# Two graph convolution layers followed by two masked multi-head attention layers

A Trainium2 kernel in raw Bass, and a series of changes to it. Each change is traced through the code, then its result is given.

`graph_phase` runs two graph layers and leaves their result in DRAM as `x_mid`; `attention_phase` then runs sixteen jobs, one per batch for each of two attention layers. A job walks 64 units of one head and one query tile: PE forms scores, VectorE masks them and takes the row minimum, ScalarE exponentiates, and PE transposes the probabilities and multiplies them by the values. Blocks from the tables EARLY, MID and NEXT share the bank `g_ps` and weave in the projections and output of the job and its neighbours, with matmul operands split into high and low parts. Pool handles most of the normalization and most of the sums in the three `xe` buffers, and the sync queue loads and stores them. Every engine has its own program, and counting semaphores such as `g_free`, `hn_done`, `pt_done` and `epi_done` order them.

## The inputs

The reference program's inputs, by name, type and shape:

~~~text
x: float32 [8, 1024, 256]
adj: float32 [1024, 1024]
L0_gnn_weight: float32 [256, 256]
L0_gnn_bias: float32 [256]
L1_gnn_weight: float32 [256, 256]
L1_gnn_bias: float32 [256]
L2_gnn_w_qkv: float32 [256, 768]
L2_gnn_w_proj: float32 [256, 256]
L2_gnn_b_proj: float32 [256]
L2_gnn_ln_gamma: float32 [256]
L2_gnn_ln_beta: float32 [256]
L3_gnn_Wq: float32 [256, 256]
L3_gnn_bq: float32 [256]
L3_gnn_Wk: float32 [256, 256]
L3_gnn_bk: float32 [256]
L3_gnn_Wv: float32 [256, 256]
L3_gnn_bv: float32 [256]
L3_gnn_Wo: float32 [256, 256]
L3_gnn_bo: float32 [256]
~~~

## The kernel

This version passes the check below. Parts that the changes do not touch are left out, as marked.

~~~python
from contextlib import ExitStack
import concourse.bass as bass
from concourse import mybir
F32 = mybir.dt.float32
F32R = mybir.dt.float32r
ALU = mybir.AluOpType
ACT = mybir.ActivationFunctionType
AX_X = mybir.AxisListType.X
P = 128
EPS = 1e-5
HEADS = 8
BIG = 3.0e38
def wait_apart(eng, begun, sem, value):
    value = value if isinstance(value, int) else eng.to_reg(value)
    eng.wait_ge(begun, 1)
    eng.wait_ge(sem, value)
def make_identity(nc, pool, ident, made):
    nc.gpsimd.memset(ident[:], 0.0).then_inc(made, 1)
    pool.wait_ge(made, 1)
    nc.gpsimd.affine_select(out=ident[:], in_=ident[:], compare_op=ALU.not_equal, fill=1.0, base=0,
                            pattern=[[-1, P]], channel_multiplier=1).then_inc(made, 1)
def graph_phase(nc, a, x_mid, mask):
    B, N, D = a["x"].shape
    NT, DC = N // P, D // P
    HALF = N // 2
    HT = HALF // P
    SLOTS = 4
    ROUNDS = B // SLOTS
    YG = 2 * DC
    with ExitStack() as ctx:
        def sb(name, shape, dt=F32):
            return ctx.enter_context(nc.sbuf_tensor("g_" + name, shape, dt))
        def sem(name):
            return ctx.enter_context(nc.semaphore("g_" + name))
# ... lines 35 to 58 left out
        ps = [ctx.enter_context(nc.psum_tensor(f"g_ps{i}", [P, 512], F32)) for i in range(8)]
# ... lines 60 to 86 left out
        AT = 2 * NT
        def job_of(m):
            return m % 4 // 2, 2 * (m // 4) + m % 2, m % 2
        def x_rows(dram, batch):
            return dram[batch].rearrange("(t p) d -> p t d", p=P)
# ... lines 92 to 112 left out
        def _(pe):
# ... lines 114 to 124 left out
            def split_product(out, stat, mov, first, final):
                (s_hi, s_lo), (m_hi, m_lo) = stat, mov
                mm(out, s_hi, m_hi, start=first, stop=False)
                mm(out, s_hi, m_lo, start=False, stop=False)
                return mm(out, s_lo, m_hi, start=False, stop=final)
            def y_group(job, g, s):
                nh, c = g // DC, g % DC
                pe.wait_ge(y_free, 4 * job + g + 1)
                for m in range(NT):
                    stat = (h_hi[s][:, m, c * P:(c + 1) * P], h_lo[s][:, m, c * P:(c + 1) * P])
                    mov = (adjT_hi[:, m, nh * HALF:(nh + 1) * HALF], adjT_lo[:, m, nh * HALF:(nh + 1) * HALF])
                    last = split_product(y_ps[g][:], stat, mov, m == 0, m == NT - 1)
                last.then_inc(y_mm, 1)
            def w_blocks(job, layer, qs):
                for q in qs:
                    pe.wait_ge(y_free, 4 * job + DC * (q // 2 + 1) + 4)
                    pe.wait_ge(w_free, 4 * job + q + 1)
                    for i in range(2):
                        t = 2 * q + i
                        for c in range(DC):
                            stat = (yT_hi[:, c, t * P:(t + 1) * P], yT_lo[:, c, t * P:(t + 1) * P])
                            mov = (w_hi[:, layer, c, :], w_lo[:, layer, c, :])
                            last = split_product(w_ps[q][:, i * D:(i + 1) * D], stat, mov, c == 0, c == DC - 1)
                    last.then_inc(w_mm, 1)
            pe.wait_ge(at_free, AT)
            pe.wait_ge(w_split, 1)
            with pe.Fori(0, ROUNDS) as rnd:
                for m in range(8):
                    job = 8 * rnd + m
                    layer, _, s = job_of(m)
                    pe.wait_ge(h_done, job + 1)
                    y_group(job, 0, s)
                    if m > 0:
# ... lines 158 to 164 left out
        def _(act):
            for n in range(AT):
                m, nh = n % NT, n // NT
                act.wait_ge(at_mm, n + 1)
                nc.scalar.activation(adjT_hi[:, m, nh * HALF:(nh + 1) * HALF], ps[n % 8][:], ACT.Copy).then_inc(at_hi, 1)
            act.wait_ge(w_in, 64)
            nc.scalar.activation(w_hi[:], w_raw[:], ACT.Copy).then_inc(w_hi_done, 1)
# ... lines 172 to 175 left out
            with act.Fori(0, 8 * ROUNDS) as job:
                for g in range(YG):
                    nh, c = g // DC, g % DC
                    act.wait_ge(y_mm, 4 * job + g + 1)
                    nc.scalar.activation(yT_hi[:, c, nh * HALF:(nh + 1) * HALF], y_ps[g][:], ACT.Copy).then_inc(y_hi_done, 1)
        @block.gpsimd
        def _(pool):
            make_identity(nc, pool, ident, made)
            nc.gpsimd.memset(half_neg[:], -0.5).then_inc(made, 1)
            pool.wait_ge(made, 3)
            chain = 0
            for job in range(8 * ROUNDS):
                layer, s, _ = job_of(job % 8)
                pool.wait_ge(mv_done, job + 1)
                nc.gpsimd.tensor_scalar(var_eps[:], mv[:, :, 1], EPS, None, ALU.add).then_inc(ln_chain, 1)
                pool.wait_ge(ln_chain, chain + 1)
                nc.gpsimd.tensor_tensor(rstd[:], var_eps[:], half_neg[:], op=ALU.pow).then_inc(ln_chain, 1)
                if layer:
                    pool.wait_ge(ln_chain, chain + 2)
                    nc.gpsimd.tensor_tensor(rstd[:], rstd[:], deg_is[:], op=ALU.mult).then_inc(ln_chain, 1)
                chain += 2 + layer
                if job == 1:
# ... lines 198 to 202 left out
                    pool.wait_ge(r_chain, 3)
                    nc.gpsimd.tensor_tensor(deg_is[:], deg_is[:], deg_pos[:], op=ALU.mult).then_inc(r_chain, 1)
                    pool.wait_ge(r_chain, 4)
                pool.wait_ge(hn_done, job + 1)
                if job == 0:
                    pool.wait_ge(w_in, 64)
                nc.gpsimd.tensor_tensor(x_sb[s][:], x_sb[s][:],
                                        bias[:, layer:layer + 1, :].to_broadcast([P, NT, D]), op=ALU.add).then_inc(xb_done, 1)
        @block.vector
        def _(dve):
            def rstd_steps(job):
                return 2 * (job + 1) + 2 * (job // 4) + max(0, job % 4 - 1)
            def ln_stats(job):
                layer, s, _ = job_of(job % 8)
                if layer == 0:
                    dve.wait_ge(x_in[s], 16 * (job // 8 + 1))
                else:
                    dve.wait_ge(w_free, 4 * job)
                for t in range(NT):
                    nc.vector.bn_stats(stats[:, t, :], x_sb[s][:, t, :]).then_inc(stat_done, 1)
                dve.wait_ge(stat_done, 8 * job + 8)
                for t in range(NT):
                    last = nc.vector.bn_aggr(mv[:, t, :], stats[:, t, :])
                last.then_inc(mv_done, 1)
            def norm_split(job):
                _, s, b = job_of(job % 8)
                dve.wait_ge(ln_chain, rstd_steps(job))
                for t in range(NT):
                    last = nc.vector.tensor_scalar(hn[:, t, :], x_sb[s][:, t, :], mv[:, t, 0:1], rstd[:, t:t + 1],
                                                   ALU.subtract, ALU.mult)
                last.then_inc(hn_done, 1)
                dve.wait_ge(hn_done, job + 1)
                for th in range(2):
                    part = slice(th * HT, (th + 1) * HT)
# ... lines 237 to 244 left out
            def y_lo(job, g):
                nh, c = g // DC, g % DC
                dve.wait_ge(y_hi_done, 4 * job + g + 1)
                cols = slice(nh * HALF, (nh + 1) * HALF)
                nc.vector.tensor_tensor(yT_lo[:, c, cols], y_ps[g][:], yT_hi[:, c, cols].bitcast(F32),
                                        op=ALU.subtract).then_inc(y_free, 1)
            def add_out(job, qs):
                layer, s, _ = job_of(job % 8)
                dve.wait_ge(xb_done, job + 1)
                for q in qs:
                    dve.wait_ge(w_mm, 4 * job + q + 1)
                    for i in range(2):
                        t = 2 * q + i
                        last = nc.vector.scalar_tensor_tensor(
                            out=x_sb[s][:, t, :], in0=w_ps[q][:, i * D:(i + 1) * D],
                            scalar=deg_is[:, t:t + 1] if layer else 1.0, in1=x_sb[s][:, t, :],
                            op0=ALU.mult, op1=ALU.add)
                    last.then_inc(w_free, 1)
            ln_stats(0)
            norm_split(0)
            for n in range(AT):
# ... lines 266 to 268 left out
                nc.vector.tensor_tensor(adjT_lo[:, m, cols], ps[n % 8][:], adjT_hi[:, m, cols].bitcast(F32),
                                        op=ALU.subtract).then_inc(at_free, 1)
            dve.wait_ge(w_hi_done, 1)
            nc.vector.tensor_tensor(w_lo[:], w_raw[:], w_hi[:].bitcast(F32), op=ALU.subtract).then_inc(w_split, 1)
            for t in range(NT):
                nc.vector.memset(spare[:, t:t + 1], 0.0).then_inc(y_free if t < 4 else w_free, 1)
            jobs = 8 * ROUNDS
            for job in range(jobs):
# ... lines 277 to 289 left out
                if job == 1:
                    dve.wait_ge(deg_done, NT)
                    for t in range(NT):
                        nc.vector.tensor_scalar(mask[:, t, :], mask[:, t, :], 0.0, BIG, ALU.is_equal, ALU.mult).then_inc(mask_done, 1)
            dve.wait_ge(mask_done, NT)
UNITS = 64
EARLY = [(9, ("norm", 3)), (10, ("turn", 0)), (12, ("out", 0)), (13, ("turn", 1)), (15, ("out", 1)),
         (16, ("turn", 2)), (18, ("out", 2)), (19, ("turn", 3)), (21, ("out", 3))]
MID = [(17, ("qk", 1, 0, 0)), (20, ("qk", 1, 1, 0)), (22, ("qk", 1, 0, 1)), (23, ("qk", 1, 1, 1)),
       (25, ("norm", 0)), (42, ("norm", 1)), (57, ("norm", 2))]
NEXT = [(38, ("h", 0, 0)), (39, ("h", 0, 1)), (40, ("h", 1, 0)), (41, ("h", 1, 1)),
        (43, ("v", 0)), (45, ("v", 1)), (46, ("v", 2)), (48, ("v", 3)),
        (50, ("qk", 0, 0, 0)), (52, ("qk", 0, 1, 0)), (54, ("qk", 0, 0, 1)), (55, ("qk", 0, 1, 1))]
LN_STEP = 24
PER_JOB = len(EARLY) + len(MID) + len(NEXT)
def blocks_of(first, core, more):
    table = sorted((EARLY if not first else []) + (MID if core else []) + (NEXT if more else []))
    skip = len(EARLY) if first else 0
    return {step: (skip + i, what) for i, (step, what) in enumerate(table)}
def scalar_halves(table):
    return {u for u in range(UNITS)
            if (table[u][1][0] in ("v", "norm", "out") if u in table else u % 4 == 3)}
def attention_phase(nc, a, x_mid, x_mid2, out, mask):
    B, N, D = a["x"].shape
    NT, DC = N // P, D // P
    HD = D // HEADS
    HALF = N // 2
    HT = HALF // P
    JOBS = 2 * B
    SCALE = float(HD) ** -0.5
    GH = P // HD
    RING = 4
    XE = 3
    with ExitStack() as ctx:
        def sb(name, shape, dt=F32):
            return ctx.enter_context(nc.sbuf_tensor("t_" + name, shape, dt))
        def sem(name):
            return ctx.enter_context(nc.semaphore("t_" + name))
        def pb(name, width):
            return ctx.enter_context(nc.psum_tensor("t_" + name, [P, width], F32))
# ... lines 330 to 345 left out
        T = [sb(f"T{i}", [P, N]) for i in range(RING)]
        PT = sb("PT", [P, NT, NT, P])
# ... lines 348 to 391 left out
        pt_done = [sem(f"pt_done{i}") for i in range(2)]
        av_done = sem("av_done")
        ot_done = sem("ot_done")
        rinv_done = sem("rinv_done")
        xe_in = [sem(f"xe_in{i}") for i in range(4)]
        v_moved = sem("v_moved")
        xe_biased = sem("xe_biased")
        x_stored = sem("x_stored")
        stat2_done = sem("stat2_done")
        mv2_done = sem("mv2_done")
        var2_done = sem("var2_done")
        rstd2_done = sem("rstd2_done")
        proj_added = sem("proj_added")
        centered = sem("centered")
        ln2_chain = sem("ln2_chain")
        epi_done = sem("epi_done")
        mask_in = [sem(f"mask_in{t}") for t in range(NT)]
        mask3_done = sem("mask3_done")
        block = ctx.enter_context(nc.Block())
        FIRST_BLOCKS = len(NEXT)
        def block_at(job, k):
            return PER_JOB * job + FIRST_BLOCKS - len(EARLY) + k
        def jobs(eng, body):
            body(0, 0, None, 0)
            with eng.Fori(1, B - 1) as job:
                body(job, 0, 0, 0)
            body(B - 1, 0, 0, 1)
            body(B, 1, 0, 1)
            with eng.Fori(B + 1, JOBS - 1) as job:
                body(job, 1, 1, 1)
            body(JOBS - 1, 1, 1, None)
        def tail_block(k):
            return block_at(JOBS, k) - len(NEXT)
        def raw_weights(layer):
            width = DC * 4 * D
            return PT[:].rearrange("p a b c -> p (a b c)")[:, layer * width:(layer + 1) * width]\
                .rearrange("p (c o) -> p c o", c=DC)
        def pt_of(u, half):
            qt, keys = u % NT, slice(half * HT, (half + 1) * HT)
            return PT[:, qt, keys, :] if u // NT % 2 == 0 else PT[:, keys, qt, :]
        def x_of(layer, batch):
            return (x_mid, x_mid2)[layer][batch]
        @block.sync
        def _(sp):
            sp.dma_start(xa[:], x_of(0, 0).rearrange("(t p) d -> p t d", p=P)).then_inc(xa_in, 16)
            raw = [raw_weights(i) for i in range(2)]
            sp.dma_start(raw[0][:, :, 0:3 * D], a["L2_gnn_w_qkv"].rearrange("(c p) o -> p c o", p=P)).then_inc(raw_in[0], 16)
# ... lines 439 to 448 left out
            def load_head(job, h, slot_free, staged):
                s, rows = h % 2, slice((h % GH) * HD, (h % GH + 1) * HD)
                if slot_free is not None:
                    wait_apart(sp, raw_in[0], s_done, slot_free)
                if staged is not None:
                    sp.wait_ge(g_free, staged)
                for part in range(4):
                    dst = slice(part * HD, (part + 1) * HD)
                    sp.dma_start(q4[s][dst, :].bitcast(F32), (st_hi, st_lo)[part // 2][0][rows, :].bitcast(F32)).then_inc(head_in[s], 16)
                    sp.dma_start(k4[s][dst, :].bitcast(F32), (st_hi, st_lo)[part % 2][1][rows, :].bitcast(F32)).then_inc(head_in[s], 16)
            def load_xe(job, layer, p):
                batch = job - B * layer
                sp.dma_start(xe[p % XE][:], x_of(layer, batch)[2 * p * P:2 * (p + 1) * P, :]
                             .rearrange("(t p) d -> p t d", p=P)).then_inc(xe_in[p], 16)
            def store(job, layer, p, n):
                batch = job - B * layer
                if layer == 0:
                    wait_apart(sp, raw_in[0], epi_done, 4 * job + p + 3)
                else:
                    wait_apart(sp, raw_in[0], g_free, n + 1)
                sp.dma_start((x_mid2, out)[layer][batch, 2 * p * P:2 * (p + 1) * P, :]
                             .rearrange("(t p) d -> p t d", p=P), xe[p % XE][:]).then_inc(x_stored, 16)
            def after_store(job, p):
                wait_apart(sp, raw_in[0], x_stored, 16 * (4 * job + p + 1))
            def body(job, layer, before, after):
                table = blocks_of(before is None, True, after is not None)
                at = {what: block_at(job, k) for k, what in table.values()}
                if before is not None:
                    for p in range(XE):
                        load_xe(job - 1, before, p)
                if after is not None:
                    wait_apart(sp, raw_in[0], v_moved, job + 1)
                    sp.dma_start(xa[:], x_of(after, job + 1 - B * after).rearrange("(t p) d -> p t d", p=P)).then_inc(xa_in, 16)
                load_head(job, 2, UNITS * job + 8, None)
                if before is not None:
                    store(job - 1, before, 0, at[("out", 0)])
                load_head(job, 3, UNITS * job + 16, None)
                if before is not None:
                    after_store(job - 1, 0)
                    load_xe(job - 1, before, 3)
                    store(job - 1, before, 1, at[("out", 1)])
                    store(job - 1, before, 2, at[("out", 2)])
                load_head(job, 4, UNITS * job + 8 * 3, at[("qk", 1, 1, 1)] + 1)
                if before is not None:
                    store(job - 1, before, 3, at[("out", 3)])
                for h in range(5, HEADS):
                    load_head(job, h, UNITS * job + 8 * (h - 1), None)
                if before is not None:
                    after_store(job - 1, 3)
                if after is not None:
                    load_head(job + 1, 0, UNITS * job + 56, at[("qk", 0, 1, 1)] + 1)
                    load_head(job + 1, 1, UNITS * job + 64, None)
# ... lines 501 to 514 left out
        def _(pe):
            mm = nc.tensor.matmul
            def split_product(dst, stat, mov, first, final):
                (s_hi, s_lo), (m_hi, m_lo) = stat, mov
                mm(dst, s_hi, m_hi, start=first, stop=False)
                mm(dst, s_hi, m_lo, start=False, stop=False)
                return mm(dst, s_lo, m_hi, start=False, stop=final)
            def scores(job, u, wait):
                job, u = (job + 1, u - UNITS) if u >= UNITS else (job, u)
                h, qt = u // NT, u % NT
                if qt == 0:
                    pe.wait_ge(head_in[h % 2], 128 * (4 * job + h // 2 + 1))
                if wait is not None:
                    pe.wait_ge(t_done, wait)
                for half in range(2):
                    cols = slice(half * HALF, (half + 1) * HALF)
# ... lines 531 to 533 left out
            def transposes(job, u):
                pe.wait_ge(p_done, UNITS * job + u + 1)
                for half in range(2):
                    pe.wait_ge(pt_done[half], UNITS * job + u + 1)
                    for i in range(HT):
                        kt = half * HT + i
                        last = nc.tensor.transpose(pt_ps[half][:, i * P:(i + 1) * P],
                                                   T[u % RING][:, kt * P:(kt + 1) * P], ident[:])
                    last.then_inc(tr_done[half], 1)
            def values(job, u):
                h, kt = u // NT - 1 if u >= NT else HEADS - 1, u % NT
                if kt % HT == 0:
                    pe.wait_ge(pt_done[kt // HT], UNITS * job + u - kt + 1)
                if kt == 0 and h == HEADS // 2:
                    pe.wait_ge(v_moved, job + 1)
                if kt == 0 and h % 2 == 0 and not (isinstance(job, int) and job == 0 and h == 0):
                    pe.wait_ge(ot_done, 4 * job + h // 2)
                for j in range(HT):
                    probs = PT[:, j:NT:HT, kt, :] if h % 2 == 0 else PT[:, kt, j:NT:HT, :]
# ... lines 553 to 555 left out
            def one_block(n, what, layer, job_of_h):
                if not (isinstance(n, int) and n == 0):
                    pe.wait_ge(g_free, n)
                kind = what[0]
                if kind == "norm":
# ... lines 561 to 563 left out
                    for i in range(4):
                        t, c = 2 * what[1] + i // DC, i % DC
                        last = nc.tensor.transpose(g_ps[:, i * P:(i + 1) * P], o_sb[:, t, c * P:(c + 1) * P], ident[:])
                elif kind == "out":
                    for i in range(2):
                        for c in range(DC):
                            at = slice((DC * i + c) * P, (DC * i + c + 1) * P)
                            cols = slice(3 * D, 4 * D)
                            last = split_product(g_ps[:, i * D:(i + 1) * D], (oT_hi[:, at], oT_lo[:, at]),
                                                 (w_hi[layer][:, c, cols], w_lo[layer][:, c, cols]), c == 0, c == DC - 1)
                elif kind == "h":
                    c, nh = what[1:]
                    pe.wait_ge(hn_done, 4 * job_of_h + 2 * nh + 2)
                    for i in range(HT):
                        last = nc.tensor.transpose(g_ps[:, i * P:(i + 1) * P],
                                                   xa[:, nh * HT + i, c * P:(c + 1) * P], ident[:])
                elif kind == "qk":
                    g, w, nh = what[1:]
                    cols, toks = slice(w * D + g * P, w * D + (g + 1) * P), slice(nh * HALF, (nh + 1) * HALF)
                    for c in range(DC):
                        last = split_product(g_ps[:], (w_hi[layer][:, c, cols], w_lo[layer][:, c, cols]),
                                             (hT_hi[:, c, toks], hT_lo[:, c, toks]), c == 0, c == DC - 1)
                else:
                    cols = slice(2 * D, 3 * D)
                    for i in range(2):
# ... lines 589 to 592 left out
                last.then_inc(g_mm, 1)
            def body(job, layer, before, after):
                table = blocks_of(before is None, True, after is not None)
                for u in range(UNITS):
                    if u + 2 < UNITS or after is not None:
                        scores(job, u + 2, UNITS * job + u + 1)
                    if u in table:
                        k, what = table[u]
                        lay = before if (u, what) in EARLY else after if (u, what) in NEXT else layer
                        if what[0] == "norm":
                            pe.wait_ge(ot_done, 4 * job + what[1] + 1 if what[1] < 3 else 4 * job)
                        one_block(block_at(job, k), what, lay, job + 1)
                    if u >= NT or before is not None:
                        values(job, u)
                    transposes(job, u)
            pe.wait_ge(made, 3)
            for n, (_, what) in enumerate(NEXT):
                if n == 4:
                    pe.wait_ge(w_split, 1)
                one_block(n, what, 0, 0)
            pe.wait_ge(w_split, 2)
            scores(0, 0, None)
            scores(0, 1, None)
# ... lines 616 to 618 left out
            for k, what in blocks_of(False, False, False).values():
                if what[0] == "norm":
                    pe.wait_ge(ot_done, 4 * JOBS)
                one_block(tail_block(k), what, 1, None)
        @block.scalar
        def _(act):
            copy = nc.scalar.activation
            def hi_part(n, what, layer, job):
                kind = what[0]
                if kind == "h":
                    c, nh = what[1:]
                    act.wait_ge(g_mm, n + 1)
                    copy(hT_hi[:, c, nh * HALF:(nh + 1) * HALF], g_ps[:], ACT.Relu).then_inc(h_hi_done, 1)
                elif kind == "qk":
                    g, w, nh = what[1:]
                    if not (g == 0 and isinstance(job, int) and job == 0):
                        for s in range(2):
                            act.wait_ge(head_in[s], 128 * (4 * job + 2 * g))
                    act.wait_ge(g_mm, n + 1)
                    copy(st_hi[w][:, nh * HALF:(nh + 1) * HALF], g_ps[:], ACT.Identity,
                         bias=b_qk[:, layer, w, g:g + 1]).then_inc(qk_hi_done, 1)
                elif kind == "turn":
                    act.wait_ge(g_mm, n + 1)
                    copy(oT_hi[:], g_ps[:], ACT.Copy).then_inc(oT_hi_done, 1)
            def exp(job, u):
                job, u = (job + 1, u - UNITS) if u >= UNITS else (job, u)
                act.wait_ge(t_done, UNITS * job + u + 1)
                nc.scalar.activation(T[u % RING][:], T[u % RING][:], ACT.Exp, bias=low[:, u % RING:u % RING + 1],
                                     scale=-1.0, accum_out=rsum[:, u:u + 1]).then_inc(p_done, 1)
            def copy_pt(job, u, half):
                act.wait_ge(tr_done[half], UNITS * job + u + 1)
                copy(pt_of(u, half),
                     pt_ps[half][:].rearrange("p (k q) -> p k q", k=HT), ACT.Copy).then_inc(pt_done[half], 1)
            def copy_ot(after):
                act.wait_ge(av_done, after)
                copy(ot_sb[:], ot_ps[:], ACT.Copy).then_inc(ot_done, 1)
            def weights_hi(layer):
                act.wait_ge(raw_in[layer], (32, 64)[layer])
                raw = raw_weights(layer)
                copy(w_hi[layer][:, :, 0:D], raw[:, :, 0:D], ACT.Copy, scale=-SCALE).then_inc(w_hi_done, 1)
                copy(w_hi[layer][:, :, D:], raw[:, :, D:], ACT.Copy).then_inc(w_hi_done, 1)
            weights_hi(0)
            act.wait_ge(bias_done, 2)
            for n, (_, what) in enumerate(NEXT):
                hi_part(n, what, 0, 0)
                if n == 3:
                    weights_hi(1)
            exp(0, 0)
            def body(job, layer, before, after):
                table = blocks_of(before is None, True, after is not None)
                for u in range(UNITS):
                    if u + 1 < UNITS or after is not None:
                        exp(job, u + 1)
                    if u % (2 * NT) == NT - 1 and (u >= NT or before is not None):
                        copy_ot(UNITS * job + u + 1 - NT)
                    if u in table:
                        k, what = table[u]
                        in_next = (u, what) in NEXT
                        hi_part(block_at(job, k), what, after if in_next else layer, job + 1 if in_next else job)
                    copy_pt(job, u, 0)
                    if u in scalar_halves(table):
                        copy_pt(job, u, 1)
            jobs(act, body)
            copy_ot(UNITS * JOBS)
            for k, what in blocks_of(False, False, False).values():
                hi_part(tail_block(k), what, 1, None)
        @block.vector
        def _(dve):
            def masked(job, u, layer):
                job, u = (job + 1, u - UNITS) if u >= UNITS else (job, u)
                qt = u % NT
                if layer == 1 and isinstance(job, int) and job == B:
                    dve.wait_ge(mask3_done, qt + 1)
                wait_apart(dve, made, s_done, UNITS * job + u + 1)
                nc.vector.tensor_tensor_reduce(out=T[u % RING][:], in0=s_ps[u % 2][:], in1=mask[:, qt, :],
                                               scale=1.0, scalar=3.4e38, op0=ALU.add, op1=ALU.min,
                                               accum_out=low[:, u % RING:u % RING + 1]).then_inc(t_done, 1)
            def finish_block(n, what, layer, job):
                kind = what[0]
                if kind == "h":
                    c, nh = what[1:]
                    cols = slice(nh * HALF, (nh + 1) * HALF)
                    dve.wait_ge(h_hi_done, 4 * job + 2 * c + nh + 1)
                    nc.vector.scalar_tensor_tensor(out=hT_lo[:, c, cols], in0=g_ps[:], scalar=0.0,
                                                   in1=hT_hi[:, c, cols].bitcast(F32),
                                                   op0=ALU.max, op1=ALU.subtract).then_inc(g_free, 1)
                elif kind == "qk":
                    g, w, nh = what[1:]
                    cols = slice(nh * HALF, (nh + 1) * HALF)
                    dve.wait_ge(qk_hi_done, 8 * job + 4 * g + 2 * nh + w + 1)
                    nc.vector.scalar_tensor_tensor(out=st_lo[w][:, cols], in0=g_ps[:], scalar=b_qk[:, layer, w, g:g + 1],
                                                   in1=st_hi[w][:, cols].bitcast(F32),
                                                   op0=ALU.add, op1=ALU.subtract).then_inc(g_free, 1)
                elif kind == "v":
                    tiles = slice(2 * what[1], 2 * what[1] + 2)
# ... lines 714 to 723 left out
                elif kind == "norm":
# ... lines 725 to 729 left out
                    nc.vector.tensor_tensor(
                        o_sb[:, :, 2 * pr * HD:(2 * pr + 2) * HD].rearrange("p t (h d) -> p h t d", h=2),
                        g_ps[:].rearrange("p (h t d) -> p h t d", h=2, t=NT),
                        rinv[:, cols].rearrange("p (h t o) -> p h t o", h=2, o=1).to_broadcast([P, 2, NT, HD]),
                        op=ALU.mult).then_inc(g_free, 1)
                elif kind == "turn":
                    dve.wait_ge(oT_hi_done, 4 * job + what[1] + 1)
                    nc.vector.tensor_tensor(oT_lo[:], g_ps[:], oT_hi[:].bitcast(F32), op=ALU.subtract).then_inc(g_free, 1)
                elif layer == 0:
                    p = what[1]
# ... lines 740 to 742 left out
                    nc.vector.tensor_tensor(proj[b][:], g_ps[:].rearrange("p (t d) -> p t d", t=2),
                                            b_out[0][:].to_broadcast([P, 2, D]), op=ALU.add).then_inc(g_free, 1)
                    dve.wait_ge(g_free, n + 1)
                    for i in range(2):
                        nc.vector.bn_stats(stats2[b][:, i, :], proj[b][:, i, :]).then_inc(stat2_done, 1)
                    wait_apart(dve, made, stat2_done, 8 * job + 2 * p + 2)
                    for i in range(2):
                        last = nc.vector.bn_aggr(mv2[b][:, i, :], stats2[b][:, i, :])
                    last.then_inc(mv2_done, 1)
                else:
                    p = what[1]
                    dve.wait_ge(xe_biased, 4 * job + p + 1)
                    dve.wait_ge(g_mm, n + 1)
                    nc.vector.tensor_tensor(xe[p % XE][:], g_ps[:].rearrange("p (t d) -> p t d", t=2),
                                            xe[p % XE][:], op=ALU.add).then_inc(g_free, 1)
            def copy_pt(job, u):
                dve.wait_ge(tr_done[1], UNITS * job + u + 1)
                nc.vector.tensor_copy(pt_of(u, 1),
                                      pt_ps[1][:].rearrange("p (k q) -> p k q", k=HT)).then_inc(pt_done[1], 1)
            def ln_stats(job, t):
                if t == 0:
                    dve.wait_ge(xa_in, 16 * job + 16)
                nc.vector.bn_stats(stats[:, t, :], xa[:, t, :]).then_inc(stat_done, 1)
            def ln_mean(job):
                wait_apart(dve, made, stat_done, 8 * job + 8)
                for t in range(NT):
                    last = nc.vector.bn_aggr(mv[:, t, :], stats[:, t, :])
                last.then_inc(mv_done, 1)
            def weights_lo(layer):
                raw = raw_weights(layer)
                dve.wait_ge(w_hi_done, 2 * layer + 2)
                nc.vector.scalar_tensor_tensor(out=w_lo[layer][:, :, 0:D], in0=raw[:, :, 0:D], scalar=-SCALE,
                                               in1=w_hi[layer][:, :, 0:D].bitcast(F32), op0=ALU.mult, op1=ALU.subtract)
                nc.vector.tensor_tensor(w_lo[layer][:, :, D:], raw[:, :, D:], w_hi[layer][:, :, D:].bitcast(F32),
                                        op=ALU.subtract).then_inc(w_split, 1)
            for t in range(NT):
                ln_stats(0, t)
            ln_mean(0)
            weights_lo(0)
            wait_apart(dve, made, ln_chain, 2)
            for t in range(NT):
                last = nc.vector.tensor_scalar(xa[:, t, :], xa[:, t, :], mv[:, t, 0:1], rstd[:, t:t + 1],
                                               ALU.subtract, ALU.mult)
                if t % 2 == 1:
                    last.then_inc(hn_done, 1)
            dve.wait_ge(bias_done, 2)
            for n, (_, what) in enumerate(NEXT):
                finish_block(n, what, 0, 0)
                if n == 7:
                    weights_lo(1)
            for half in range(2):
                nc.vector.memset(spare[:, half:half + 1], 0.0).then_inc(pt_done[half], 1)
            masked(0, 0, 0)
            masked(0, 1, 0)
            def body(job, layer, before, after):
                table = blocks_of(before is None, True, after is not None)
                for u in range(UNITS):
                    if u + 2 < UNITS or after is not None:
                        masked(job, u + 2, layer if u + 2 < UNITS else after)
                    if u in table:
                        k, what = table[u]
                        early, in_next = (u, what) in EARLY, (u, what) in NEXT
                        finish_block(block_at(job, k), what, before if early else after if in_next else layer,
                                     job - 1 if early else job + 1 if in_next else job)
                    if u not in scalar_halves(table):
                        copy_pt(job, u)
                    if after is not None:
                        if LN_STEP <= u < LN_STEP + NT:
                            ln_stats(job + 1, u - LN_STEP)
                        if u == LN_STEP + NT:
                            ln_mean(job + 1)
# ... lines 814 to 817 left out
        def _(pool):
            make_identity(nc, pool, ident, made)
            nc.gpsimd.memset(half_neg[:], -0.5).then_inc(made, 1)
            nc.gpsimd.memset(b_qk[:, 0], 0.0).then_inc(bias_done, 1)
            pool.wait_ge(bias_in, 144)
            nc.gpsimd.tensor_scalar(b_qk[:, 1, 0, :], b_qk[:, 1, 0, :], -SCALE, None, ALU.mult).then_inc(bias_done, 1)
            pool.wait_ge(made, 3)
            def row_scale(job):
                wait_apart(pool, made, mv_done, job + 1)
                nc.gpsimd.tensor_scalar(var_eps[:], mv[:, :, 1], EPS, None, ALU.add).then_inc(ln_chain, 1)
                pool.wait_ge(ln_chain, 2 * job + 1)
                nc.gpsimd.tensor_tensor(rstd[:], var_eps[:], half_neg[:], op=ALU.pow).then_inc(ln_chain, 1)
            def move_v(job):
                wait_apart(pool, made, g_free, FIRST_BLOCKS if isinstance(job, int) and job == 0 else block_at(job, 0))
                if not (isinstance(job, int) and job == 0):
                    wait_apart(pool, made, av_done, UNITS * job)
                nc.gpsimd.tensor_copy(v_sb[:, :, P:2 * P], xa[:, :, 0:P]).then_inc(v_moved, 1)
            def bias_xe(job, layer, p):
                pool.wait_ge(xe_in[p], 16 * (job + 1))
                nc.gpsimd.tensor_tensor(xe[p % XE][:], xe[p % XE][:], (beta, b_out[1])[layer][:].to_broadcast([P, 2, D]),
                                        op=ALU.add).then_inc(xe_biased, 1)
            def add_ln(job, p):
                b = p % 2
                wait_apart(pool, made, mv2_done, 4 * job + p + 1)
                nc.gpsimd.tensor_scalar(var2[:], mv2[b][:, :, 1], EPS, None, ALU.add).then_inc(var2_done, 1)
                pool.wait_ge(xe_biased, 4 * job + p + 1)
                nc.gpsimd.tensor_tensor(xe[p % XE][:], xe[p % XE][:], proj[b][:], op=ALU.add).then_inc(proj_added, 1)
                pool.wait_ge(proj_added, 4 * job + p + 1)
                nc.gpsimd.tensor_tensor(proj[b][:], proj[b][:], mv2[b][:, :, 0:1].to_broadcast([P, 2, D]),
                                        op=ALU.subtract).then_inc(ln2_chain, 1)
                pool.wait_ge(var2_done, 4 * job + p + 1)
                nc.gpsimd.tensor_tensor(rstd2[b][:], var2[:], half_neg[:, 0:2], op=ALU.pow).then_inc(rstd2_done, 1)
                pool.wait_ge(ln2_chain, 3 * (4 * job + p) + 1)
                nc.gpsimd.tensor_tensor(proj[b][:], proj[b][:], gamma[:].to_broadcast([P, 2, D]),
                                        op=ALU.mult).then_inc(ln2_chain, 1)
                pool.wait_ge(ln2_chain, 3 * (4 * job + p) + 2)
                pool.wait_ge(rstd2_done, 4 * job + p + 1)
                nc.gpsimd.tensor_tensor(proj[b][:], proj[b][:],
                                        rstd2[b][:].rearrange("p (t o) -> p t o", o=1).to_broadcast([P, 2, D]),
                                        op=ALU.mult).then_inc(ln2_chain, 1)
                pool.wait_ge(ln2_chain, 3 * (4 * job + p) + 3)
                nc.gpsimd.tensor_tensor(xe[p % XE][:], xe[p % XE][:], proj[b][:], op=ALU.add).then_inc(epi_done, 1)
            def norm(job):
                pool.wait_ge(ln_chain, 2 * job + 2)
                for p in range(NT // 2):
                    tiles = slice(2 * p, 2 * p + 2)
                    nc.gpsimd.tensor_tensor(xa[:, tiles, :], xa[:, tiles, :], mv[:, tiles, 0:1].to_broadcast([P, 2, D]),
                                            op=ALU.subtract).then_inc(centered, 1)
                    pool.wait_ge(centered, 4 * job + p - 3)
                    nc.gpsimd.tensor_tensor(xa[:, tiles, :], xa[:, tiles, :],
                                            rstd[:, tiles].rearrange("p (t o) -> p t o", o=1).to_broadcast([P, 2, D]),
                                            op=ALU.mult).then_inc(hn_done, 1)
            def epilogue(job, layer):
                for p in range(XE):
                    bias_xe(job, layer, p)
                for p in range(4):
                    if layer == 0:
                        add_ln(job, p)
                    if p == XE - 1:
                        bias_xe(job, layer, XE)
            def mask3():
                for t in range(NT):
                    pool.wait_ge(t_done, UNITS * (B - 1) + UNITS - NT + t + 1)
                    pool.dma_start(mask[:, t, :], a["adj"][t * P:(t + 1) * P, :]).then_inc(mask_in[t], 16)
                for t in range(NT):
                    pool.wait_ge(mask_in[t], 16)
                    nc.gpsimd.tensor_scalar(mask[:, t, :], mask[:, t, :], 1.0, -1.0e9, ALU.subtract, ALU.mult)\
                        .then_inc(mask3_done, 1)
            row_scale(0)
            for b in range(2):
                nc.gpsimd.memset(spare[:, 2 + b:3 + b], 0.0).then_inc(epi_done, 1)
            def body(job, layer, before, after):
                move_v(job)
                if before is not None:
                    epilogue(job - 1, before)
                if after is not None:
                    row_scale(job + 1)
                    norm(job + 1)
                if layer != after and after is not None:
                    mask3()
            jobs(pool, body)
            epilogue(JOBS - 1, 1)
def build_program(nc, a, out):
    N = a["adj"].shape[0]
    B, _, D = a["x"].shape
    x_mid = nc.dram_tensor("x_after_graph_layers", (B, N, D), F32, kind="Internal").ap()
    x_mid2 = nc.dram_tensor("x_after_layer_2", (B, N, D), F32, kind="Internal").ap()
    with nc.sbuf_tensor("mask", [P, N // P, N], F32) as mask:
        graph_phase(nc, a, x_mid, mask)
        attention_phase(nc, a, x_mid, x_mid2, out, mask)
_INS = ["x", "adj", "L0_gnn_weight", "L0_gnn_bias", "L1_gnn_weight", "L1_gnn_bias", "L2_gnn_w_qkv",
        "L2_gnn_w_proj", "L2_gnn_b_proj", "L2_gnn_ln_gamma", "L2_gnn_ln_beta", "L3_gnn_Wq", "L3_gnn_bq",
        "L3_gnn_Wk", "L3_gnn_bk", "L3_gnn_Wv", "L3_gnn_bv", "L3_gnn_Wo", "L3_gnn_bo"]
def kernel(**inputs):
# ... lines 912 to 917 left out
    for name in _INS:
        arr = _np.ascontiguousarray(inputs[name])
        arrays["in_" + name] = arr
        aps[name] = nc.dram_tensor("in_" + name, arr.shape, _mybir.dt.from_np(arr.dtype), kind="ExternalInput").ap()
    out = nc.dram_tensor("out", inputs["x"].shape, _mybir.dt.float32, kind="ExternalOutput").ap()
# ... lines 923 to 926 left out
~~~

## The check

Each version is built for the chip and then run in the instruction-level simulator with its race detector on. The run must end, and the outputs must be finite and agree with the reference within bounds. A version can fail by a data race (a PSUM bank conflict among them), a semaphore race, a deadlock, NaN or inf, wrong values, a read of memory that it has not written, or a refusal by the build. The simulator fills memory that was never written with NaN and refuses most reads of bytes that still belong to an earlier tile.

## Change 1, to the kernel above

~~~diff
--- before.py
+++ after.py
@@ -667,16 +667,16 @@
             def body(job, layer, before, after):
                 table = blocks_of(before is None, True, after is not None)
                 for u in range(UNITS):
+                    if u % 16 == 8 and (u >= 24 or before is not None):
+                        copy_ot(UNITS * job + u - NT)
                     if u + 1 < UNITS or after is not None:
                         exp(job, u + 1)
-                    if u % (2 * NT) == NT - 1 and (u >= NT or before is not None):
-                        copy_ot(UNITS * job + u + 1 - NT)
                     if u in table:
                         k, what = table[u]
                         in_next = (u, what) in NEXT
                         hi_part(block_at(job, k), what, after if in_next else layer, job + 1 if in_next else job)
                     copy_pt(job, u, 0)
-                    if u in scalar_halves(table):
+                    if u % 4 == 3:
                         copy_pt(job, u, 1)
             jobs(act, body)
             copy_ot(UNITS * JOBS)
~~~

The change moves the `copy_ot` call from the step before each head pair to the start of the next, and makes ScalarE take the second `copy_pt` half wherever `u % 4 == 3`. Two things are to be checked: whether ScalarE and VectorE together copy each second half exactly once per step for `pt_done[1]`, and whether `ot_done` still rises before PE's `values` needs it.

ScalarE now runs `copy_pt(job, u, 1)` where `u % 4 == 3`, while VectorE still tests `if u not in scalar_halves(table)`. In job 0 `table` holds only MID and NEXT. Up to step 22 the two tests agree: 3, 7, 11, 15 and 19 are ScalarE's, and the `qk` steps 17, 20 and 22 are VectorE's. Step 23 holds `("qk", 1, 1, 1)`, which `scalar_halves` leaves out, so VectorE copies; 23 % 4 is 3, so ScalarE copies too.

Both copies wait for `tr_done[1]` at 24, and neither waits for the other. Both read `pt_ps[1]` and write one PT slice. The Trainium skill, under "PSUM — Partial Sum Buffer", says two engines on one bank and quadrant collide, reads against reads included. Step 25 is a second fault, met later: its `norm` excludes VectorE, 25 % 4 is 1, and nobody copies.

The moved `copy_ot` at steps 8, 24, 40 and 56 passes the same `av_done` counts, 0, 16, 32 and 48 past `UNITS * job`, that it passed one step earlier. The unordered pair at step 23 decides.

Verdict: it fails with a data race.

Result: the version failed with a data race.

~~~text
PsumBankConflict: PSUM bank conflict (core 0): Activation READ(t_pt_ps1) and the earlier DVE READ(t_pt_ps1) both use PSUM bank 5, partitions 0-31, and nothing orders them: the earlier instruction is DVE instruction #794 and engine Activation is only synchronized with DVE instructions through #790. Two engines may not access one 2048-byte PSUM bank within the same 32-partition quadrant at the same time, reads included and whether or not their bytes overlap (here partitions 0-127 on DVE and 0-127 on Activation): the bank is one single-ported RAM per partition and the hardware does not arbitrate. On trn2 the NEFF runs to completion and NRT reports TRAINIUM_NC_ERROR_TYPE_PSUM_COLLISION (NRT_EXEC_COMPLETED_WITH_ERR, code 1004), a colliding read can return corrupted data and a colliding Activation or DVE write is mostly dropped; measured for every pairing of a PE write, an Activation read or write and a DVE read or write in one block, clean across quadrants and across banks. Order the two with a semaphore wait, or put them on different banks. (neuron-cc's scheduler fences such pairs, in a pass concourse does not run; Tile serializes the accesses to each PSUM bank.)
[cut]
~~~

## Change 2, to the kernel above

~~~diff
--- before.py
+++ after.py
@@ -482,10 +482,10 @@
                 load_head(job, 2, UNITS * job + 8, None)
                 if before is not None:
                     store(job - 1, before, 0, at[("out", 0)])
+                    after_store(job - 1, 0)
+                    load_xe(job - 1, before, 3)
                 load_head(job, 3, UNITS * job + 16, None)
                 if before is not None:
-                    after_store(job - 1, 0)
-                    load_xe(job - 1, before, 3)
                     store(job - 1, before, 1, at[("out", 1)])
                     store(job - 1, before, 2, at[("out", 2)])
                 load_head(job, 4, UNITS * job + 8 * 3, at[("qk", 1, 1, 1)] + 1)
@@ -573,7 +573,7 @@
                                                  (w_hi[layer][:, c, cols], w_lo[layer][:, c, cols]), c == 0, c == DC - 1)
                 elif kind == "h":
                     c, nh = what[1:]
-                    pe.wait_ge(hn_done, 4 * job_of_h + 2 * nh + 2)
+                    pe.wait_ge(hn_done, 8 * job_of_h + 4 * nh + 4)
                     for i in range(HT):
                         last = nc.tensor.transpose(g_ps[:, i * P:(i + 1) * P],
                                                    xa[:, nh * HT + i, c * P:(c + 1) * P], ident[:])
~~~

The change issues `after_store` and the fourth `load_xe` ahead of `load_head` for head 3, and gives PE new `hn_done` thresholds before the `h` transposes. Two things are to be checked: whether `xe[0]` is reloaded only after its store has completed, with no wait cycle, and whether the increments made on `hn_done` reach each new threshold exactly when the matching `xa` tiles are normalized.

`store(job - 1, before, 0, at[("out", 0)])` stands ahead of `after_store(job - 1, 0)`, which waits for `x_stored` at 16 * (4 * (job - 1) + 1). The preceding body's `after_store` for `p` 3, where there is one, has collected all earlier stores, so this count needs the new store in full before `load_xe(job - 1, before, 3)` refills `xe[0]`. That store already preceded head 3's load, so the added wait is only for a DMA to land. This place holds.

In the prologue VectorE increments `hn_done` only where `t % 2 == 1`, four times for eight tiles. PE calls `one_block(n, what, 0, 0)`: `("h", 0, 0)` asks for 4 and proceeds, but `("h", 0, 1)` asks for 4 + 4 = 8.

Further increments come from Pool's `norm(job + 1)`. Pool first stops in `move_v(0)`, which waits for `g_free` at 12. VectorE has raised `g_free` to 1 and waits for `h_hi_done` at 2. ScalarE must supply that and waits for `g_mm` at 2. PE raises `g_mm` to 2 only after `hn_done` reaches 8, so the circle is closed.

Verdict: it deadlocks.

Result: the version deadlocked.

~~~text
DeadlockException: Deadlock detected!
simulate(): machine quiescent with 38 timeline(s) still parked — deadlock:
  core 0 I-12462: parked on SemWait { wait: SyncWait { sync_type: semaphore, id: 144, ant_name: Some("t_g_mm"), wait_mode: sem_ge_imm, wait_value: Some(2), wait_reg: None }, receive_overhead_ns: 8 }
  core 0 I-12464: parked on DeviceAcquire { device: Engine { engine: Activation, component: WAIT_STAGE }, role: OTHER, parts: DeviceParts { mask: 65535, mode: 0 } }
  core 0 I-12466: parked on DeviceAcquire { device: Engine { engine: Activation, component: WAIT_STAGE }, role: OTHER, parts: DeviceParts { mask: 65535, mode: 0 } }
  core 0 I-12468: parked on DeviceAcquire { device: Engine { engine: Activation, component: WAIT_STAGE }, role: OTHER, parts: DeviceParts { mask: 65535, mode: 0 } }
[cut]
~~~

## Change 3, to the kernel above

~~~diff
--- before.py
+++ after.py
@@ -308,7 +308,7 @@
     return {step: (skip + i, what) for i, (step, what) in enumerate(table)}
 def scalar_halves(table):
     return {u for u in range(UNITS)
-            if (table[u][1][0] in ("v", "norm", "out") if u in table else u % 4 == 3)}
+            if (table[u][1][0] in ("v", "norm", "out") if u in table else u % 4 == 1)}
 def attention_phase(nc, a, x_mid, x_mid2, out, mask):
     B, N, D = a["x"].shape
     NT, DC = N // P, D // P
@@ -839,10 +839,10 @@
             def add_ln(job, p):
                 b = p % 2
                 wait_apart(pool, made, mv2_done, 4 * job + p + 1)
-                nc.gpsimd.tensor_scalar(var2[:], mv2[b][:, :, 1], EPS, None, ALU.add).then_inc(var2_done, 1)
                 pool.wait_ge(xe_biased, 4 * job + p + 1)
                 nc.gpsimd.tensor_tensor(xe[p % XE][:], xe[p % XE][:], proj[b][:], op=ALU.add).then_inc(proj_added, 1)
                 pool.wait_ge(proj_added, 4 * job + p + 1)
+                nc.gpsimd.tensor_scalar(var2[:], mv2[b][:, :, 1], EPS, None, ALU.add).then_inc(var2_done, 1)
                 nc.gpsimd.tensor_tensor(proj[b][:], proj[b][:], mv2[b][:, :, 0:1].to_broadcast([P, 2, D]),
                                         op=ALU.subtract).then_inc(ln2_chain, 1)
                 pool.wait_ge(var2_done, 4 * job + p + 1)
~~~

The change shifts ScalarE's default second-half copies from `u % 4 == 3` to `u % 4 == 1` in `scalar_halves`, and computes `var2` after the `proj_added` wait in `add_ln`. Two things are to be checked: whether each second half is still copied once, with `pt_done[1]` rising in step order, and whether `var2` is written after its previous reader finishes and before `pow` reads it.

ScalarE copies `if u in scalar_halves(table)` and VectorE `if u not in scalar_halves(table)`, on tables both build by the same `blocks_of` call from the arguments `jobs` passes. The sets are complements for any remainder, so each step has one second-half copy. A memset puts `pt_done[1]` at 1. PE's `transposes` waits for `UNITS * job + u + 1`, meaning every earlier copy, before it refills `pt_ps[1]` and raises `tr_done[1]`, which copy u waits for. The copies therefore run in step order on either engine. `transposes` also needs `exp` of unit u, which ScalarE issues before its step u and so before any copy of that step, so no circle arises.

`var2` is one buffer. Each `add_ln` waits for `rstd2_done` at `4 * job + p + 1`, the increment of `pow`, before its last multiplication, so the next call writes `var2` after that read. The moved `tensor_scalar` raises `var2_done` once per call, and the wait for `4 * job + p + 1` still stands before `pow`. Such waits are the safe form: the Trainium skill's "GPSIMD Engine Reference" says consecutive Pool instructions are no barrier between the Q7 cores. The subtraction in between leaves `var2` alone.

Verdict: it passes the check.

Result: the version passed the check.
